# Final quantised feed-forward pass: centring, rounding and their semaphores redistributed over the Scalar, Vector and GpSimd engines

A Trainium2 kernel in raw Bass, reviewed for correctness before it was run.

## The reference

~~~python
import numpy as np
import jax
import jax.numpy as jnp
def _softmax(x, axis=-1):
    return jax.nn.softmax(x, axis=axis)
def _gelu(x):
    return jax.nn.gelu(x, approximate=True)
def _silu(x):
    return jax.nn.silu(x)
def _sigmoid(x):
    return jax.nn.sigmoid(x)
def _layernorm(x, axis=-1, eps=1e-05):
    m = jnp.mean(x, axis=axis, keepdims=True)
    v = jnp.var(x, axis=axis, keepdims=True)
    return (x - m) / jnp.sqrt(v + eps)
def _scatter_add(tgt, idx, src, axis=0):
    return tgt.at[idx].add(src)
def _segment_sum(src, seg, n):
    return jax.ops.segment_sum(src, seg, n)
kernel_name = 'mk_flamingo_gated_d2_seqx_r4_d2bd43'
def setup_inputs(seed: int=0):
    np.random.seed(seed)
    _w = jnp.asarray
    def _rec_inputs():
        import jax
        import jax.numpy as jnp
        _rk = jax.random.key(seed)
        x = -0.0002928 + 1 * jax.random.normal(jax.random.fold_in(_rk, 1), (128, 128, 256), jnp.float32)
        _lenS = 128 - jax.random.randint(jax.random.fold_in(_rk, 7), (128,), 0, max(1, 128 // 4) + 1, jnp.int32)
        _lenS2 = 128 - jax.random.randint(jax.random.fold_in(_rk, 8), (128,), 0, max(1, 128 // 4) + 1, jnp.int32)
        _ctx_1024P = jax.random.normal(jax.random.fold_in(_rk, 11), (128, 16, 256), jnp.float32)
        _ctx_1024c = jax.random.dirichlet(jax.random.fold_in(_rk, 511), 0.3 * jnp.ones((16,), jnp.float32), (128, 128))
        _ctx_1024t = jnp.einsum('bsk,bkd->bsd', _ctx_1024c, _ctx_1024P)
        _ctx_1024t = _ctx_1024t * jax.lax.rsqrt(jnp.mean(jnp.square(_ctx_1024t)) + 1e-12) * 0.953939
        ctx_1024 = -1.39393e-06 + 0.999914 * (_ctx_1024t + 0.3 * jax.random.normal(jax.random.fold_in(_rk, 611), (128, 128, 256), jnp.float32))
        _validS = jnp.arange(128)[None, :] < _lenS[:, None]
        _validS2 = jnp.arange(128)[None, :] < _lenS2[:, None]
        _causal = jnp.tril(jnp.ones((128, 128), dtype=bool))
        mask_BxSxS2_ik1 = jnp.where(jnp.broadcast_to(_validS2[:, None, :], (128, 128, 128)), 1, 0).astype(jnp.int32)
        _g = jax.random.normal(jax.random.fold_in(_rk, 9001), (2, 2), jnp.float32)
        _g = jnp.sign(_g) * jnp.maximum(jnp.abs(_g), 1.0) + (_g == 0) * 1.0
        g_xattn = _g[0]
        g_ffn = _g[1]
        return (x, ctx_1024, mask_BxSxS2_ik1, g_xattn, g_ffn)
    x, ctx_1024, mask_BxSxS2_ik1, g_xattn, g_ffn = _rec_inputs()
    def _L0_xattn_setup():
        import jax, jax.numpy as jnp
        import numpy as np
        HEADS = 16
        key = jax.random.key(seed)
        k1, k2, k3 = jax.random.split(key, 3)
        B, S, D = (2, 512, 256)
        return {'query': jax.random.normal(k1, (B, S, D), dtype=jnp.float32), 'key': jax.random.normal(k2, (B, S, D), dtype=jnp.float32), 'value': jax.random.normal(k3, (B, S, D), dtype=jnp.float32)}
    _L0_xattn_all = _L0_xattn_setup()
    _L0_xattn_in = {k: v for k, v in _L0_xattn_all.items() if k in ()}
    del _L0_xattn_all
    def _L0_ffn_setup():
        import jax, jax.numpy as jnp
        import numpy as np
        FEATURES = 256
        D_IN = 256
        def fp8_gemm_optimized(x, input_scale, kernel, kernel_scale):
            s_in = input_scale[0]
            s_k = kernel_scale[0]
            x_q = (x.astype(jnp.float32) / s_in).astype(jnp.float8_e4m3fn)
            k_q = (kernel.astype(jnp.float32) / s_k).astype(jnp.float8_e4m3fn)
            y = jnp.dot(x_q.astype(jnp.float32), k_q.astype(jnp.float32), preferred_element_type=jnp.float32)
            return y * (s_in * s_k)
        key = jax.random.key(seed)
        kx, kk, kb = jax.random.split(key, 3)
        x = jax.random.normal(kx, (4, 2048, D_IN), dtype=jnp.float32)
        limit = np.sqrt(6.0 / (D_IN + FEATURES)).astype(np.float32)
        kernel = jax.random.uniform(kk, (D_IN, FEATURES), dtype=jnp.float32, minval=-limit, maxval=limit).astype(jnp.bfloat16)
        input_scale = jnp.ones((1,), dtype=jnp.float32)
        kernel_scale = jnp.ones((1,), dtype=jnp.float32)
        bias = jnp.zeros((FEATURES,), dtype=jnp.bfloat16)
        return {'x': x, 'kernel': kernel, 'input_scale': input_scale, 'kernel_scale': kernel_scale, 'bias': bias}
    _L0_ffn_all = _L0_ffn_setup()
    _L0_ffn_in = {k: v for k, v in _L0_ffn_all.items() if k in ('kernel', 'input_scale', 'kernel_scale', 'bias')}
    del _L0_ffn_all
    def _L1_xattn_setup():
        import jax, jax.numpy as jnp
        import numpy as np
        INPUT_DIM = 256
        HEADS = 16
        D_K = INPUT_DIM // HEADS
        B, S = (4, 512)
        key = jax.random.key(seed)
        ks = jax.random.split(key, 12)
        scale = 1.0 / np.sqrt(INPUT_DIM)
        inp = {'q': jax.random.normal(ks[0], (B, S, INPUT_DIM), jnp.float32), 'k': jax.random.normal(ks[1], (B, S, INPUT_DIM), jnp.float32), 'v': jax.random.normal(ks[2], (B, S, INPUT_DIM), jnp.float32), 'mask': jax.random.randint(ks[3], (B, S, S), 0, 2, jnp.int32), 'Wq': jax.random.normal(ks[4], (INPUT_DIM, INPUT_DIM), jnp.float32) * scale, 'bq': jnp.zeros((INPUT_DIM,), jnp.float32), 'Wk': jax.random.normal(ks[5], (INPUT_DIM, INPUT_DIM), jnp.float32) * scale, 'bk': jnp.zeros((INPUT_DIM,), jnp.float32), 'Wv': jax.random.normal(ks[6], (INPUT_DIM, INPUT_DIM), jnp.float32) * scale, 'bv': jnp.zeros((INPUT_DIM,), jnp.float32), 'Wo': jax.random.normal(ks[7], (INPUT_DIM, INPUT_DIM), jnp.float32) * scale, 'bo': jnp.zeros((INPUT_DIM,), jnp.float32)}
        return inp
    _L1_xattn_all = _L1_xattn_setup()
    _L1_xattn_in = {k: v for k, v in _L1_xattn_all.items() if k in ('Wq', 'bq', 'Wk', 'bk', 'Wv', 'bv', 'Wo', 'bo')}
    del _L1_xattn_all
    def _L1_ffn_setup():
        import jax, jax.numpy as jnp
        import numpy as np
        EPS = 1e-05
        THRESHOLD = 0.7
        QMAX = 127.0
        def _fake_quant_act(x):
            scale = jnp.maximum(jnp.max(jnp.abs(x)), 1e-08) / QMAX
            q = jnp.round(jnp.clip(x / scale, -QMAX, QMAX)) * scale
            return x + jax.lax.stop_gradient(q - x)
        def _ternary_quant_weight(w):
            absw = jnp.abs(w)
            delta = THRESHOLD * jnp.mean(absw)
            mask = (absw > delta).astype(w.dtype)
            alpha = jnp.sum(absw * mask) / jnp.maximum(jnp.sum(mask), 1.0)
            wq = alpha * jnp.sign(w) * mask
            return w + jax.lax.stop_gradient(wq - w)
        key = jax.random.key(seed)
        k1, k2 = jax.random.split(key)
        B, S, D_IN, D_OUT = (4, 2048, 256, 256)
        x = jax.random.normal(k1, (B, S, D_IN), dtype=jnp.float32)
        weight = jax.random.normal(k2, (D_OUT, D_IN), dtype=jnp.float32) * np.sqrt(2.0 / D_IN)
        gamma = jnp.ones((D_IN,), dtype=jnp.float32)
        beta = jnp.zeros((D_IN,), dtype=jnp.float32)
        return {'x': x, 'weight': weight, 'gamma': gamma, 'beta': beta}
    _L1_ffn_all = _L1_ffn_setup()
    _L1_ffn_in = {k: v for k, v in _L1_ffn_all.items() if k in ('weight', 'gamma', 'beta')}
    del _L1_ffn_all
    return {'x': x, 'ctx_1024': ctx_1024, 'mask_BxSxS2_ik1': mask_BxSxS2_ik1, 'g_xattn': g_xattn, 'g_ffn': g_ffn, 'L0_ffn_kernel': _L0_ffn_in['kernel'], 'L0_ffn_input_scale': _L0_ffn_in['input_scale'], 'L0_ffn_kernel_scale': _L0_ffn_in['kernel_scale'], 'L0_ffn_bias': _L0_ffn_in['bias'], 'L1_xattn_Wq': _L1_xattn_in['Wq'], 'L1_xattn_bq': _L1_xattn_in['bq'], 'L1_xattn_Wk': _L1_xattn_in['Wk'], 'L1_xattn_bk': _L1_xattn_in['bk'], 'L1_xattn_Wv': _L1_xattn_in['Wv'], 'L1_xattn_bv': _L1_xattn_in['bv'], 'L1_xattn_Wo': _L1_xattn_in['Wo'], 'L1_xattn_bo': _L1_xattn_in['bo'], 'L1_ffn_weight': _L1_ffn_in['weight'], 'L1_ffn_gamma': _L1_ffn_in['gamma'], 'L1_ffn_beta': _L1_ffn_in['beta']}
def reference(x, ctx_1024, mask_BxSxS2_ik1, g_xattn, g_ffn, L0_ffn_kernel, L0_ffn_input_scale, L0_ffn_kernel_scale, L0_ffn_bias, L1_xattn_Wq, L1_xattn_bq, L1_xattn_Wk, L1_xattn_bk, L1_xattn_Wv, L1_xattn_bv, L1_xattn_Wo, L1_xattn_bo, L1_ffn_weight, L1_ffn_gamma, L1_ffn_beta):
    import jax
    import jax.numpy as jnp
    def _L0_xattn_ref(query, key, value):
        import jax, jax.numpy as jnp
        import numpy as np
        HEADS = 16
        B, S, D = query.shape
        H = HEADS
        dh = D // H
        q = query.reshape(B, S, H, dh)
        k = key.reshape(B, S, H, dh)
        v = value.reshape(B, S, H, dh)
        scale = 1.0 / jnp.sqrt(jnp.asarray(dh, dtype=query.dtype))
        scores = jnp.einsum('bqhd,bkhd->bhqk', q, k) * scale
        probs = jax.nn.softmax(scores, axis=-1)
        out = jnp.einsum('bhqk,bkhd->bqhd', probs, v)
        return out.reshape(B, S, D)
    def _L0_ffn_ref(x, kernel, input_scale, kernel_scale, bias):
        import jax, jax.numpy as jnp
        import numpy as np
        FEATURES = 256
        D_IN = 256
        def fp8_gemm_optimized(x, input_scale, kernel, kernel_scale):
            s_in = input_scale[0]
            s_k = kernel_scale[0]
            x_q = (x.astype(jnp.float32) / s_in).astype(jnp.float8_e4m3fn)
            k_q = (kernel.astype(jnp.float32) / s_k).astype(jnp.float8_e4m3fn)
            y = jnp.dot(x_q.astype(jnp.float32), k_q.astype(jnp.float32), preferred_element_type=jnp.float32)
            return y * (s_in * s_k)
        dtype = jnp.bfloat16
        x = x.astype(dtype)
        orig_shape = x.shape
        x2 = x.reshape(-1, x.shape[-1])
        y = fp8_gemm_optimized(x2, input_scale, kernel, kernel_scale)
        y = y.astype(dtype) + bias
        return y.reshape(orig_shape[:-1] + (FEATURES,))
    def _L1_xattn_ref(q, k, v, mask, Wq, bq, Wk, bk, Wv, bv, Wo, bo):
        import jax, jax.numpy as jnp
        import numpy as np
        INPUT_DIM = 256
        HEADS = 16
        D_K = INPUT_DIM // HEADS
        B, S = (4, 512)
        bs = q.shape[0]
        def proj(x, W, b):
            return (x @ W.T + b).reshape(bs, -1, HEADS, D_K).transpose(0, 2, 1, 3)
        qh, kh, vh = (proj(q, Wq, bq), proj(k, Wk, bk), proj(v, Wv, bv))
        scores = jnp.einsum('bhqd,bhkd->bhqk', qh, kh) / jnp.sqrt(jnp.float32(D_K))
        scores = jnp.where(mask[:, None] == 0, jnp.float32(-1000000000.0), scores)
        attn = jax.nn.softmax(scores, axis=-1)
        ctx = jnp.einsum('bhqk,bhkd->bhqd', attn, vh)
        concat = ctx.transpose(0, 2, 1, 3).reshape(bs, -1, INPUT_DIM)
        return concat @ Wo.T + bo
    def _L1_ffn_ref(x, weight, gamma, beta):
        import jax, jax.numpy as jnp
        import numpy as np
        EPS = 1e-05
        THRESHOLD = 0.7
        QMAX = 127.0
        def _fake_quant_act(x):
            scale = jnp.maximum(jnp.max(jnp.abs(x)), 1e-08) / QMAX
            q = jnp.round(jnp.clip(x / scale, -QMAX, QMAX)) * scale
            return x + jax.lax.stop_gradient(q - x)
        def _ternary_quant_weight(w):
            absw = jnp.abs(w)
            delta = THRESHOLD * jnp.mean(absw)
            mask = (absw > delta).astype(w.dtype)
            alpha = jnp.sum(absw * mask) / jnp.maximum(jnp.sum(mask), 1.0)
            wq = alpha * jnp.sign(w) * mask
            return w + jax.lax.stop_gradient(wq - w)
        mu = jnp.mean(x, axis=-1, keepdims=True)
        var = jnp.mean(jnp.square(x - mu), axis=-1, keepdims=True)
        xn = (x - mu) * jax.lax.rsqrt(var + EPS) * gamma + beta
        xq = _fake_quant_act(xn)
        wq = _ternary_quant_weight(weight)
        return jnp.einsum('bsi,oi->bso', xq, wq)
    x = x + jnp.tanh(g_xattn[0]) * _L0_xattn_ref(_layernorm(x, axis=-1), ctx_1024, ctx_1024)
    x = x + jnp.tanh(g_ffn[0]) * _L0_ffn_ref(_layernorm(x, axis=-1), L0_ffn_kernel, L0_ffn_input_scale, L0_ffn_kernel_scale, L0_ffn_bias)
    x = x + jnp.tanh(g_xattn[1]) * _L1_xattn_ref(_layernorm(x, axis=-1), ctx_1024, ctx_1024, mask_BxSxS2_ik1, L1_xattn_Wq, L1_xattn_bq, L1_xattn_Wk, L1_xattn_bk, L1_xattn_Wv, L1_xattn_bv, L1_xattn_Wo, L1_xattn_bo)
    x = x + jnp.tanh(g_ffn[1]) * _L1_ffn_ref(_layernorm(x, axis=-1), L1_ffn_weight, L1_ffn_gamma, L1_ffn_beta)
    return x
_drawn_inputs = setup_inputs
def setup_inputs(seed=0):
    import zlib
    import numpy as np
    out = dict(_drawn_inputs(seed))
    spreads = {'g_ffn': (-1.0, 0.2),
     'L0_ffn_bias': (0.0, 0.1),
     'L1_xattn_bq': (0.0, 0.515),
     'L1_xattn_bk': (0.0, 0.8),
     'L1_xattn_bv': (0.0, 0.1),
     'L1_xattn_bo': (0.0, 0.1),
     'L1_ffn_gamma': (1.0, 0.2),
     'L1_ffn_beta': (0.0, 0.1)}
    factors = {}
    for name, (base, spread) in spreads.items():
        noise = np.random.default_rng([zlib.crc32(name.encode()), seed]).standard_normal(out[name].shape)
        drawn = base * np.exp(spread * noise) if base else spread * noise
        out[name] = jnp.asarray(drawn.astype(out[name].dtype))
    for name, factor in factors.items():
        out[name] = (out[name] * factor).astype(out[name].dtype)
    return out
~~~

## The kernel before

This version passed the check below.

Parts that the change does not touch are left out, as marked.

~~~python
from contextlib import ExitStack
import concourse.bass as bass
from concourse import mybir
FP32 = mybir.dt.float32
BF16 = mybir.dt.bfloat16
I32 = mybir.dt.int32
U32 = mybir.dt.uint32
ALU = mybir.AluOpType
ACT = mybir.ActivationFunctionType
AX = mybir.AxisListType
P = 128
D = 256
H = 16
DH = D // H
G = 4
HG = H // G
DC = D // P
BLK = P // DH
SHIFT_ROW = 7 * DH
VW = DH + 1
RING = 4
UNROLL = 2 * RING
EPS = 1e-5
SCALE = float(DH) ** -0.5
MASKED = -float(2 ** 32)
ROUND = 1.5 * 2.0 ** 23
# ... lines 27 to 31 left out
EXPONENT = 0x7F800000
QMAX = 127.0
THRESHOLD = 0.7
def build(nc, x, ctx, mask, g_xattn, g_ffn, f8_kernel, in_scale, kernel_scale, f8_bias,
          wq, bq, wk, bk, wv, bv, wo, bo, w_tern, gamma, beta, out):
    NB = x.shape[0]
# ... lines 38 to 44 left out
    with stack:
        def sb(name, shape, dt):
            return stack.enter_context(nc.sbuf_tensor(name, shape, dt))
        def ps(name, shape, dt):
            return stack.enter_context(nc.psum_tensor(name, shape, dt))
        def sem(name):
            return stack.enter_context(nc.semaphore(name))
        X = sb("X", [P, NB * D], FP32)
# ... lines 53 to 73 left out
        QK = [sb(f"QK{n}", [P, G, 2, HG * DH], FP32) for n in range(RING)]
# ... lines 75 to 77 left out
        V = [sb(f"V{n}", [P, H, VW], FP32) for n in range(RING)]
        probs = [sb(f"probs{n}", [P, HG, P], FP32) for n in range(2)]
        U = [t[:, :, :, :].rearrange("p g w n -> p (g w n)").rearrange("p (c t) -> p c t", c=4) for t in QK]
        UM = [parts[n // 2][:, n % 2 * 16:n % 2 * 16 + 16, :, :].rearrange("p a b d -> p (a b d)").bitcast(FP32)
# ... lines 82 to 137 left out
        bank_exp = [exp_pair[:, n, :, :] for n in range(2)]
        bank_t = [ps(f"bank_t{n}", [P, 512], FP32) for n in range(2)]
        bank_o = ps("bank_o", [P, 512], FP32)
        bank_m = ps("bank_m", [P, 512], FP32)
        bank_tb = [b[:, :].bitcast(BF16) for b in bank_t]
        bank_mb = bank_m[:, :].bitcast(BF16)
        bank_xb = [b.rearrange("p h t -> p (h t)").bitcast(BF16) for b in bank_max]
# ... lines 145 to 193 left out
        attn_x = sem("attn_x")
        x_added = sem("x_added")
        fq_made = sem("fq_made")
        fq_T = sem("fq_T")
        fq_out = sem("fq_out")
        fy_made = sem("fy_made")
        slot_used = sem("slot_used")
        ctx_used = sem("ctx_used")
        mask_used = sem("mask_used")
        in_Td = sem("in_Td")
        in_out = sem("in_out")
        qk_made = sem("qk_made")
        v_proj = sem("v_proj")
        qkv_read = sem("qkv_read")
        last_T = sem("last_T")
        last_out = sem("last_out")
        qk_biased = sem("qk_biased")
        mask_Td = sem("mask_Td")
        mask_out = sem("mask_out")
        cn_made = sem("cn_made")
        cn_T = sem("cn_T")
        cn_out = sem("cn_out")
        y_made = sem("y_made")
        y_read = sem("y_read")
        last_normed = sem("last_normed")
        last_scaled = sem("last_scaled")
        c_centred = sem("c_centred")
        c_read = sem("c_read")
        c_scaled = sem("c_scaled")
        c_levels = sem("c_levels")
        scale_in = sem("scale_in")
        scale_all = sem("scale_all")
        x_done = sem("x_done")
        stored = [sem(f"stored{n}") for n in range(RING)]
        def head(n, which, h):
            return stk[n][:, which, h, :]
        def part(n, b, which=None):
            if which is None:
                return parts[n][:, :, b, :]
            v = parts[n][:, :, :, :].rearrange("p (g w h) b d -> p g w h b d", g=G, w=2)
            return v[:, :, which, :, b, :]
        def two(n, which, b):
            v = parts[n][:, :, :, :].rearrange("p (g w h) b d -> p g w h (b d)", g=G, w=2)
            return v[:, :, which, :, b * DH:(b + 2) * DH]
        def steps(run, lo, hi, first, last, engine, close=lambda: None):
            def outside(i):
                run(i, i % RING, lambda off: 0 <= i + off < NB)
                close()
            for i in range(lo, first):
                outside(i)
            with engine.Fori(first, last - UNROLL + 1, UNROLL) as i:
                for k in range(UNROLL):
                    run(i + k, (first + k) % RING, lambda off: True)
                close()
            for i in range(last, hi):
                outside(i)
        def steps_a(run, engine, close=lambda: None):
            def outside(i):
                run(i, i % UNROLL, lambda off: 0 <= i + off < NB)
                close()
            for i in range(A_LO, A_FIRST):
                outside(i)
            with engine.Fori(A_FIRST, A_LAST - UNROLL + 1, UNROLL) as i:
                for k in range(UNROLL):
                    run(i + k, (A_FIRST + k) % UNROLL, lambda off: True)
# ... lines 259 to 261 left out
        A_LO, A_HI, A_FIRST, A_LAST = -6, NB + 5, 6, 6 + (NB - 12) // UNROLL * UNROLL
        B_LO, B_HI, B_FIRST, B_LAST = -4, NB + 4, 4, 4 + (NB - 8) // UNROLL * UNROLL
        def xs(b):
            if isinstance(b, int):
                return X[:, b * D:(b + 1) * D]
# ... lines 267 to 276 left out
        def xs_pair(b):
            if isinstance(b, int):
                return X[:, b * D:(b + 2) * D]
            return X[:, bass.ds(b * D, 2 * D)]
        def steps_c(run, lo, hi, first, last, engine, close=lambda: None):
            def outside(i):
                run(i, i % RING, lambda off: 0 <= i + off < NB // 2)
                close()
            for i in range(lo, first):
                outside(i)
            with engine.Fori(first, last - RING + 1, RING) as i:
                for k in range(RING):
                    run(i + k, (first + k) % RING, lambda off: True)
# ... lines 290 to 292 left out
        C_FIRST, C_LAST = 4, 4 + (NB // 2 - 8) // RING * RING
        def col(t, b, w=1):
            return t[:, b:b + 1] if isinstance(b, int) else t[:, bass.ds(b, 1)]
        @block.sync
        def _(sp):
            for tile, src in ((gate[:, 0:2], rows(g_xattn)), (gate[:, 2:4], rows(g_ffn)),
# ... lines 299 to 303 left out
                              (gamma_bc[:, :], rows(gamma)), (beta_bc[:, :], rows(beta)),
                              *((gb_T[:, n, c:c + 1], v[c * P:(c + 1) * P].rearrange("(p a) -> p a", a=1))
                                for n, v in enumerate((gamma, beta)) for c in range(DC))):
                sp.dma_start(tile, src).then_inc(consts_in, 16)
# ... lines 308 to 310 left out
            def step_a(i, k, live):
# ... lines 312 to 317 left out
                if live(6):
                    sp.dma_start(xs(i + 6), at(x_d, i + 6)).then_inc(x_in[(k + 6) % UNROLL], 16)
            for i in range(A_LO, A_FIRST):
                step_a(i, i % UNROLL, lambda off, i=i: 0 <= i + off < NB)
# ... lines 322 to 346 left out
            sp.wait_ge(pass_ends[1], 5)
            def step_c(i, k):
                sp.wait_ge(x_done, 1)
                sp.sem_inc(x_done, -1)
# ... lines 351 to 354 left out
            for k in range(RING):
                sp.wait_ge(stored[k], 16 * (NB // 2 // RING))
        @block.gpsimd
        def _(pool):
# ... lines 359 to 388 left out
            def split_parts(k2, k4):
                pool.wait_ge(high_made, 1)
                pool.sem_inc(high_made, -1)
                nc.gpsimd.tensor_tensor(rest[:, :].rearrange("p (h d) -> p h d", d=DH),
                                        QK[k4][:, :, :, :].rearrange("p g w (h d) -> p (g w h) d", d=DH),
                                        part(k2, 0), ALU.subtract).then_inc(rest_made, 1)
            def split_low(k2):
                pool.wait_ge(mid_made, 1)
                pool.sem_inc(mid_made, -1)
                nc.gpsimd.tensor_tensor(part(k2, 2), rest[:, :].rearrange("p (h d) -> p h d", d=DH),
                                        part(k2, 1), ALU.subtract).then_inc(low_made, 1)
            def step_a(i, k, live):
                odd = k % 2 == 1
                if odd and live(-5):
                    pool.wait_ge(grid_made, 1)
                    pool.sem_inc(grid_made, -1)
                    mine(nc.gpsimd.tensor_tensor(a_t, a_t, a_e, ALU.add))
                    settle()
                    nc.gpsimd.tensor_tensor(ff_qq[:, :, :].rearrange("p b n -> p (b n)"), a_t, a_e, ALU.subtract)\
                      .then_inc(fq_made, 1)
                if live(1):
                    s = (k + 1) % RING
                    pool.wait_ge(in_out, 1)
                    pool.sem_inc(in_out, -1)
                    mine(nc.gpsimd.tensor_scalar(UM[s][:, :, 0, :], U[s], heads_eo[:, 0:1], 0.0, ALU.mult, ALU.add))
                    nc.gpsimd.tensor_scalar(UM[s][:, :, 1, :], U[s], heads_eo[:, 1:2], 0.0, ALU.mult, ALU.add)\
                      .then_inc(m_made, 1)
                    v_ins = nc.gpsimd.tensor_scalar(V[s][:, :, 0:DH], a_ctx[s].rearrange("p (h d) -> p h d", d=DH),
                                                    gate[:, 0:1], 0.0, ALU.mult, ALU.add)
                    if live(5):
                        mine(v_ins)
# ... lines 420 to 424 left out
                if live(-2):
                    pool.wait_ge(attn_x, 1)
                    pool.sem_inc(attn_x, -1)
                    pool.sem_inc(attn_read, 1)
                    nc.gpsimd.tensor_tensor(xs(i - 2), xs(i - 2), attn[:, :], ALU.add).then_inc(x_added, 1)
                if odd and (live(3) or live(-3)):
                    s = k // 2 % 2
                    pool.wait_ge(stats_made, 1)
                    pool.sem_inc(stats_made, -1)
                    mine(nc.gpsimd.tensor_tensor(a_var[:, :], a_stat[:, s, :, 1],
                                                 eps_col[:, 0:1].broadcast_to([P, 4]), ALU.add))
                    mine(nc.gpsimd.tensor_tensor(a_shift[:, s, :], zero_col[:, 0:1].broadcast_to([P, 4]),
                                                 a_stat[:, s, :, 0], ALU.subtract))
                    settle()
                    mine(nc.gpsimd.tensor_tensor(a_rstd[:, s, :], a_var[:, :],
                                                 eps_col[:, 1:2].broadcast_to([P, 4]), ALU.pow))
                    settle()
                    nc.gpsimd.tensor_tensor(a_shift[:, s, :], a_shift[:, s, :], a_rstd[:, s, :], ALU.mult)\
                      .then_inc(norm_made, 1)
            hand_back()
# ... lines 445 to 447 left out
            def step_b(i, k, live):
                if live(-3):
                    pool.wait_ge(fstats_made, 1)
                    pool.sem_inc(fstats_made, -1)
                    s = (k + 1) % 2
                    inverse_root(rstd_f[s][:, 0:1], rstd_f[s][:, 1:2], stat_f[s][:, 1:2]).then_inc(frstd_made, 1)
                if live(3):
                    pool.wait_ge(stats_made, 1)
                    pool.sem_inc(stats_made, -1)
                    s = (k + 3) % RING
                    inverse_root(rstd[s][:, 0:1], rstd[s][:, 1:2], stat[s][:, 1:2]).then_inc(rstd_made, 1)
                if live(-4):
                    pool.wait_ge(last_normed, 1)
                    pool.sem_inc(last_normed, -1)
                    mine(nc.gpsimd.tensor_tensor(ff_t[:, :], ff_t[:, :], gamma_bc[:, :], ALU.mult))
                    settle()
                    nc.gpsimd.tensor_tensor(ff_t[:, :], ff_t[:, :], beta_bc[:, :], ALU.add).then_inc(last_scaled, 1)
                if live(2):
                    split_parts(k % 2, k % 2)
                    mine(nc.gpsimd.tensor_tensor(xs(i + 2), xs(i + 2), bo_bc[:, :], ALU.add))
                    split_low(k % 2)
            steps(step_b, B_LO, B_HI, B_FIRST, B_LAST, pool, hand_back)
            pool.wait_ge(scale_in, 1)
            nc.gpsimd.partition_all_reduce(nmax[:, 1:2], nmax[:, 0:1], P, bass.bass_isa.ReduceOp.max)\
              .then_inc(scale_all, 1)
            pool.drain().then_inc(pass_ends[1], 1)
            pool.wait_ge(pass_ends[1], 5)
            def step_c(i, k, live):
                if live(-4):
                    pool.wait_ge(c_read, 1)
                    pool.sem_inc(c_read, -1)
                for n in range(2):
                    last = nc.gpsimd.tensor_scalar(c_x[k][:, n * D:(n + 1) * D], xs(2 * i + n), col(rstd4, 2 * i + n),
                                                   col(c_shift, 2 * i + n), ALU.mult, ALU.add)
                last.then_inc(c_centred, 1)
            steps_c(step_c, 0, NB // 2, C_FIRST, C_LAST, pool)
        @block.scalar
        def _(act):
            act.wait_ge(consts_in, 16 * 16)
            nc.scalar.activation(gate[:, :], gate[:, :], ACT.Tanh).then_inc(gates_made, 1)
            for n in range(4):
                act.wait_ge(set_w_T, n + 1)
                nc.scalar.activation(wT[n][:, :, :].rearrange("p c n -> p (c n)"), bank_t[n % 2][:, :], ACT.Copy)\
                  .then_inc(set_w_out, 1)
            act.wait_ge(set_w_T, 5)
            nc.scalar.activation(tern[:, :, :].rearrange("p c n -> p (c n)"), bank_t[0][:, :], ACT.Copy)\
              .then_inc(tern_made, 1)
            def copy_stack(k2, g, bank=None):
                act.wait_ge(stack_T, g + 1)
                bank = g % 2 if bank is None else bank
                nc.scalar.activation(stk[k2][:, :, g * HG:(g + 1) * HG, :].rearrange("p w h t -> p w (h t)"),
                                     bank_tb[bank].rearrange("p (w n) -> p w n", w=2), ACT.Copy).then_inc(stack_out, 1)
            def exp_group(g):
                act.wait_ge(scores, g + 1)
                nc.scalar.activation(probs[g % 2][:, :, :], bank_exp[g % 2][:, :, :], ACT.Exp,
                                     scale=SCALE).then_inc(probs_made, 1)
            def copy_shift():
                act.wait_ge(shift_Td, 1)
                act.sem_inc(shift_Td, -1)
                nc.scalar.activation(shift_T[:, :], bank_xb[0][0:2 * H, 0:P], ACT.Copy).then_inc(shift_out, 1)
            def copy_attn():
                act.wait_ge(attn_made, 1)
                act.sem_inc(attn_made, -1)
# ... lines 511 to 520 left out
            def exp_pair_of(n):
                act.wait_ge(scores, 1)
                act.sem_inc(scores, -1)
                nc.scalar.activation(a_probs[n], exp_pair[:, :, :, :].rearrange("p i h t -> p (i h) t"), ACT.Exp,
                                     scale=SCALE).then_inc(probs_made, 1)
            def normed(dst, b, s, n):
                return nc.scalar.activation(dst, xs(b), ACT.Identity, bias=a_shift[:, s, n:n + 1],
                                            scale=a_rstd[:, s, n:n + 1])
            def step_a(i, k, live):
                odd = k % 2 == 1
# ... lines 531 to 534 left out
                if live(1):
                    act.wait_ge(in_Td, 1)
                    act.sem_inc(in_Td, -1)
                    nc.scalar.activation(U[(k + 1) % RING].rearrange("p c t -> p (c t)"), bank_t[0][:, :], ACT.Copy)\
                      .then_inc(in_out, 1)
                if live(-1):
                    exp_pair_of(1)
                if odd and live(-5):
                    act.wait_ge(fq_T, 1)
                    act.sem_inc(fq_T, -1)
                    nc.scalar.activation(ff_qT2[:, :, :].rearrange("p c t -> p (c t)"), bank_tb[1][:, 4 * P:8 * P],
                                         ACT.Copy, scale=F8_UP).then_inc(fq_out, 1)
                if not odd and (live(2) or live(-4)):
                    act.wait_ge(norm_made, 1)
                    act.sem_inc(norm_made, -1)
                s = (k // 2 + 1) % 2
                if live(2):
                    normed(a_xn[k % 2], i + 2, s, 2 + k % 2).then_inc(xn_made, 1)
                if not odd and live(-4):
                    normed(ff_xy[:, 0, :], i - 4, s, 0)
                    normed(ff_xy[:, 1, :], i - 3, s, 1).then_inc(fx_made, 1)
                if live(-1):
                    exp_pair_of(0)
                if odd and live(-5):
                    act.wait_ge(fy_made, 1)
                    act.sem_inc(fy_made, -1)
                    nc.scalar.activation(a_y.rearrange("p b n -> p (b n)"), bank_m[:, :], ACT.Copy,
                                         scale=scales[:, 3:4]).then_inc(y_out, 1)
                if live(-1):
                    copy_attn()
# ... lines 565 to 567 left out
            def step_b(i, k, live):
                if live(2):
                    act.wait_ge(in_Td, 1)
                    act.sem_inc(in_Td, -1)
                    nc.scalar.activation(in_T[:, :, :].rearrange("p c t -> p (c t)"), bank_t[1][:, :], ACT.Copy)\
                      .then_inc(in_out, 1)
                if live(-1):
# ... lines 575 to 585 left out
                if live(1):
                    copy_stack((k + 1) % 2, 1, 0)
                if live(-2):
                    act.wait_ge(cn_T, 1)
                    act.sem_inc(cn_T, -1)
                    nc.scalar.activation(attn_nT.rearrange("p c t -> p (c t)"), bank_m[:, 0:D],
                                         ACT.Copy).then_inc(cn_out, 1)
                if live(2):
                    mid(k % 2)
                if live(-1):
                    exp_group(3)
                if live(0):
                    copy_shift()
                    act.wait_ge(mask_Td, 1)
                    act.sem_inc(mask_Td, -1)
                    nc.scalar.activation(mask_T[k % 2], bank_xb[1][:, 0:P], ACT.Copy).then_inc(mask_out, 1)
                if live(1):
                    copy_stack((k + 1) % 2, 2, 0)
                if live(-1):
                    act.sem_inc(scores, -G)
                    copy_attn()
                if live(1):
                    act.sem_inc(stack_T, -(G - 1))
            steps(step_b, B_LO, B_HI, B_FIRST, B_LAST, act)
            act.drain().then_inc(pass_ends[1], 1)
            act.wait_ge(pass_ends[1], 5)
            def step_c(i, k, live):
                act.wait_ge(fq_T, 1)
                act.sem_inc(fq_T, -1)
                for c in range(DC):
                    last = nc.scalar.activation(c_f[k % 2][:, c, :, :],
                                                bank_t[k % 2][:, :].rearrange("p (b c t) -> p c b t", b=2, c=DC)[:, c],
                                                ACT.Identity, bias=gb_T[:, 1, c:c + 1], scale=gb_T[:, 0, c:c + 1])
                    if c == 0 and live(4):
                        last.then_inc(c_read, 1)
                last.then_inc(fq_out, 1)
            steps_c(step_c, 0, NB // 2, C_FIRST, C_LAST, act)
        @block.vector
        def _(vec):
            own = [0]
            def mine(ins):
                own[0] += 1
                ins.then_inc(vec_own, 1)
                return own[0]
            def settle(n=None):
                vec.wait_ge(vec_own, own[0] if n is None else n)
            def hand_back():
                mine(vec.drain())
                vec.wait_ge(vec_own, own[0])
                vec.sem_inc(vec_own, -own[0])
                own[0] = 0
            v = nc.vector
            mine(v.memset(ones, 1.0))
            mine(v.memset(a_stat[:, :, :, :], 1.0))
            mine(v.memset(bank_o[:, :], 0.0))
            vec.wait_ge(consts_in, 16 * 16)
            mine(v.reciprocal(scales[:, 2:3], scales[:, 0:1]))
            mine(v.reciprocal(inv_sk[:, :], scales[:, 1:2]))
            mine(v.tensor_tensor(scales[:, 3:4], scales[:, 0:1], scales[:, 1:2], ALU.mult))
            settle()
            mine(v.tensor_scalar(scales[:, 3:4], scales[:, 3:4], 1.0 / (F8_UP * F8_DOWN), None, ALU.mult))
            vec.wait_ge(ident_made, 2)
            eo = identf[:, :].rearrange("p (a e d) -> p a e d", e=2, d=DH)
            for e in range(2):
                mine(v.tensor_reduce(heads_eo[:, e:e + 1], eo[:, :, e, :], axis=AX.XY, op=ALU.max))
            def round_f8(dst, t, e):
# ... lines 652 to 654 left out
                settle()
                mine(v.tensor_tensor(t, t, e, ALU.add))
                settle()
                return v.tensor_tensor(dst, t, e, ALU.subtract)
            for c in range(DC):
                mine(v.tensor_scalar(ff_t[:, :], f8_w[:, c, :], inv_sk[:, :], None, ALU.mult))
# ... lines 661 to 669 left out
                settle()
                mine(v.scalar_tensor_tensor(f8_w[:, c, :], ff_t[:, :], 0.0, attn[:, :], ALU.mult, ALU.add))
                settle()
            vec.wait_ge(weights_in, 16 * 5)
            wt = X[:, (NB - 2) * D:NB * D]
            absw = rest[:, :]
            mine(v.scalar_tensor_tensor(absw, wt, -1.0, wt, ALU.mult, ALU.max))
# ... lines 677 to 691 left out
            settle()
            v.tensor_tensor(wt, above, below, ALU.subtract).then_inc(tern_sum, 1)
            vec.wait_ge(tern_tot, 2)
            mine(v.tensor_scalar(nmax[:, 5:6], bank_m[:, 1:2], 1.0, None, ALU.max))
# ... lines 696 to 704 left out
            def normed(dst, b, mean, rs):
                return v.tensor_scalar(dst, xs(b), mean, rs, ALU.subtract, ALU.mult)
            def parts_copies(k2):
                def copy(dst, src, last):
# ... lines 709 to 730 left out
            def shift_low(n_hi):
                settle(n_hi)
                v.tensor_tensor(shift[:, H:2 * H], nmax[:, :], shift[:, 0:H], ALU.subtract).then_inc(shift_made, 1)
            bank_oh = bank_o[:, :].rearrange("p (h c) -> p h c", h=H)
            def attn_normed():
# ... lines 736 to 745 left out
            def step_a(i, k, live):
# ... lines 747 to 780 left out
                if live(0):
                    settle(n_hi)
                    v.tensor_tensor(sh_v[:, :, :, 1], nmax[:, :].rearrange("p (i b) -> p i b", i=4),
                                    sh_v[:, :, :, 0], ALU.subtract).then_inc(shift_made, 1)
                if live(-2):
                    settle(n_bn)
# ... lines 787 to 813 left out
            def step_b(i, k, live):
# ... lines 815 to 847 left out
                if live(-4):
                    vec.wait_ge(frstd_made, 1)
                    vec.sem_inc(frstd_made, -1)
                    mine(v.tensor_copy(col(rstd4, i - 4), rstd_f[here][:, 0:1]))
                    mine(v.tensor_copy(stat4[:, i - 4, :] if isinstance(i, int) else
                                       stat4[:, bass.ds(i - 4, 1), :].rearrange("p o n -> p (o n)"),
# ... lines 854 to 863 left out
                if live(3):
                    settle(n_all)
                    mine(v.tensor_scalar(mask_s[s3][:, 1:2], mask_s[s3][:, 0:1], -MASKED, MASKED, ALU.mult, ALU.add))
                    n_s = mine(v.tensor_scalar(mask_s[s3][:, 2:3], mask_s[s3][:, 0:1], -1.0, 1.0,
                                               ALU.mult, ALU.add))
                if live(2):
                    vec.wait_ge(qk_made, 1)
                    vec.sem_inc(qk_made, -1)
                    settle(n_bias)
                    mine(v.scalar_tensor_tensor(QK[here][:, :, 0, :], view(bank_m[:, 0:D]),
                                                mask_s[s2][:, 2:3], view(ff_e[:, :]), ALU.mult, ALU.add))
                    v.tensor_tensor(QK[here][:, :, 1, :], view(bank_m[:, D:2 * D]), view(bqk_bc[:, 1, :]), ALU.add)\
                     .then_inc(qk_biased, 1)
                if live(0):
# ... lines 878 to 881 left out
                if live(2):
                    vec.wait_ge(v_proj, 1)
                    vec.sem_inc(v_proj, -1)
                    v.tensor_tensor(V[s2][:, :, 0:DH], bank_t[1][:, 0:D].rearrange("p (h d) -> p h d", d=DH),
                                    bv_bc[:, :].rearrange("p (h d) -> p h d", d=DH), ALU.add).then_inc(qkv_read, 1)
                if live(0):
                    shift_low(n_hi)
# ... lines 889 to 895 left out
                if live(-4):
                    vec.wait_ge(last_scaled, 1)
                    vec.sem_inc(last_scaled, -1)
                    mine(v.tensor_reduce(col(absmax, i - 4), ff_t[:, :], axis=AX.X, op=ALU.max,
                                         apply_absolute_value=True))
                if live(1):
                    vec.wait_ge(last_T, 1)
                    vec.sem_inc(last_T, -1)
                    v.tensor_copy(stk[nxt][:, :, (G - 1) * HG:, :].rearrange("p w h t -> p w (h t)"),
                                  bank_tb[1].rearrange("p (w n) -> p w n", w=2)).then_inc(last_out, 1)
                if live(2):
                    vec.wait_ge(low_made, 1)
                    vec.sem_inc(low_made, -1)
                    copies = parts_copies(here)
                    for n in range(5):
                        copies[n]()
                    copies[5]().then_inc(parts_made, 1)
            steps(step_b, B_LO, B_HI, B_FIRST, B_LAST, vec, hand_back)
            v.tensor_reduce(nmax[:, 0:1], absmax[:, :], axis=AX.X, op=ALU.max).then_inc(scale_in, 1)
            vec.wait_ge(scale_all, 1)
            mine(v.tensor_scalar(nmax[:, 2:3], nmax[:, 1:2], 1e-8, 1.0 / QMAX, ALU.max, ALU.mult))
            settle()
            mine(v.reciprocal(nmax[:, 3:4], nmax[:, 2:3]))
            mine(v.tensor_tensor(nmax[:, 4:5], nmax[:, 2:3], alpha[:, :], ALU.mult))
            settle()
            mine(v.tensor_scalar(rstd4[:, :], rstd4[:, :], nmax[:, 3:4], None, ALU.mult))
            mine(v.tensor_scalar(gb_T[:, 1, :], gb_T[:, 1, :], nmax[:, 3:4], None, ALU.mult))
            settle()
            mine(v.scalar_tensor_tensor(c_shift[:, :], stat4[:, :, 0], -1.0, rstd4[:, :], ALU.mult, ALU.mult))
            hand_back()
            vec.drain().then_inc(pass_ends[1], 1)
            vec.wait_ge(pass_ends[1], 5)
            def c_step(i, k, live):
                if live(0):
                    vec.wait_ge(fq_out, 1)
                    vec.sem_inc(fq_out, -1)
                    v.tensor_scalar(c_qT[k % 2].rearrange("p c b t -> p (c b t)"),
                                    c_f[k % 2].rearrange("p c b t -> p (c b t)"), ROUND, ROUND, ALU.add, ALU.subtract)\
                     .then_inc(fq_made, 1)
                if live(-1):
                    vec.wait_ge(fy_made, 1)
                    vec.sem_inc(fy_made, -1)
                    v.scalar_tensor_tensor(xs_pair(2 * i - 2), bank_max[(k + 1) % 2].rearrange("p h t -> p (h t)"),
                                           nmax[:, 4:5], xs_pair(2 * i - 2), ALU.mult, ALU.add).then_inc(x_done, 1)
            steps_c(c_step, 0, NB // 2 + 1, C_FIRST, C_LAST, vec)
        @block.tensor
        def _(pe):
            pe.wait_ge(ident_made, 2)
            pe.wait_ge(weights_in, 16 * 5)
            mm = nc.tensor.matmul
            def weight_T(n):
                w = X[:, (NB - 10 + 2 * n) * D:(NB - 8 + 2 * n) * D]
                for ic in range(DC):
                    for oc in range(DC):
                        last = nc.tensor.transpose(
                            bank_t[n % 2][:, (ic * DC + oc) * P:(ic * DC + oc + 1) * P],
                            w[:, oc * D + ic * P:oc * D + (ic + 1) * P], identf[:, :])
                last.then_inc(set_w_T, 1)
            for n in range(4):
                if n >= 2:
                    pe.wait_ge(set_w_out, n - 1)
                weight_T(n)
            pe.wait_ge(tern_sum, 1)
            mm(bank_m[:, 0:1], ones, nmax[:, 0:1], start=True, stop=True).then_inc(tern_tot, 1)
            pe.wait_ge(tern_sum, 2)
            mm(bank_m[:, 1:3], ones, nmax[:, 3:5], start=True, stop=True).then_inc(tern_tot, 1)
            pe.wait_ge(set_w_out, 4)
            weight_T(4)
            pe.wait_ge(setup_done, 1)
            def max_group(k2, g, masked=None):
                if g >= 2:
                    pe.wait_ge(max_read, g - 1)
# ... lines 968 to 1049 left out
            def step_a(i, k, live):
# ... lines 1051 to 1079 left out
                if odd and live(-5):
                    pe.wait_ge(fq_made, 1)
                    pe.sem_inc(fq_made, -1)
                    for n in range(2 * DC):
                        last = nc.tensor.transpose(bank_tb[1][:, (4 + n) * P:(5 + n) * P],
                                                   ff_qq[:, n // DC, n % DC * P:(n % DC + 1) * P], ident[:, :])
                    last.then_inc(fq_T, 1)
                if live(0):
                    pe.wait_ge(max_read, 1)
# ... lines 1089 to 1099 left out
                if odd and live(-5):
                    pe.wait_ge(fq_out, 1)
                    pe.sem_inc(fq_out, -1)
                    for b in range(2):
# ... lines 1104 to 1112 left out
            def step_b(i, k, live):
# ... lines 1114 to 1168 left out
                if live(2):
                    for c in range(DC):
                        last = mm(bank_t[1][:, 0:D], in_T[:, DC + c, :], wvT[:, c, :],
                                  start=c == 0, stop=c == DC - 1)
                    last.then_inc(v_proj, 1)
# ... lines 1174 to 1186 left out
                    last.then_inc(cn_T, 1)
                if live(0):
                    shift_transpose()
                    nc.tensor.transpose(bank_xb[1][:, 0:P], mask_b[k % RING], ident[:, :])\
                      .then_inc(mask_Td, 1)
                if live(1):
                    stack_group(nxt, 3, 1, 0, last_T)
                if live(1):
                    stack_group(nxt, 2, 0, 2)
                if live(-1):
                    weigh_group(last4, 2)
                if live(-2):
                    pe.wait_ge(cn_out, 1)
                    pe.sem_inc(cn_out, -1)
                    for c in range(DC):
                        last = mm(bank_m[:, D:2 * D], attn_nT[:, c, :], woT[:, c, :], start=c == 0, stop=c == DC - 1)
                    last.then_inc(y_made, 1)
                if live(-1):
                    weigh_group(last4, 3)
                    pe.sem_inc(probs_made, -G)
            steps(step_b, B_LO, B_HI, B_FIRST, B_LAST, pe)
            pe.drain().then_inc(pass_ends[1], 1)
            pe.wait_ge(pass_ends[1], 5)
            def step_c(i, k, live):
                if live(1):
                    pe.wait_ge(c_centred, 1)
                    pe.sem_inc(c_centred, -1)
                    for n in range(2 * DC):
                        last = nc.tensor.transpose(bank_t[(k + 1) % 2][:, n * P:(n + 1) * P],
                                                   c_x[(k + 1) % RING][:, n * P:(n + 1) * P], identf[:, :])
                    last.then_inc(fq_T, 1)
                if live(0):
                    pe.wait_ge(fq_made, 1)
                    pe.sem_inc(fq_made, -1)
                    y = bank_max[k % 2].rearrange("p h t -> p (h t)")
                    for n in range(2 * DC):
                        last = mm(y[:, n // DC * D:(n // DC + 1) * D], c_qT[k % 2][:, n % DC, n // DC, :],
                                  tern[:, n % DC, :], start=n % DC == 0, stop=n % DC == DC - 1)
                    last.then_inc(fy_made, 1)
            steps_c(step_c, -1, NB // 2, C_FIRST, C_LAST, pe)
INPUTS = ['x', 'ctx_1024', 'mask_BxSxS2_ik1', 'g_xattn', 'g_ffn', 'L0_ffn_kernel', 'L0_ffn_input_scale',
          'L0_ffn_kernel_scale', 'L0_ffn_bias', 'L1_xattn_Wq', 'L1_xattn_bq', 'L1_xattn_Wk', 'L1_xattn_bk',
          'L1_xattn_Wv', 'L1_xattn_bv', 'L1_xattn_Wo', 'L1_xattn_bo', 'L1_ffn_weight', 'L1_ffn_gamma',
          'L1_ffn_beta']
def kernel(**inputs):
    import numpy as np
    import concourse.bacc as bacc
    from concourse.bass_utils import run_bass_kernel_spmd
    nc = bacc.Bacc("TRN2", target_bir_lowering=False, num_devices=1)
    arrays, args = {}, []
    for name in INPUTS:
        a = np.ascontiguousarray(inputs[name])
        arrays[f"in_{name}"] = a
        args.append(nc.dram_tensor(f"in_{name}", a.shape, mybir.dt.from_np(a.dtype), kind="ExternalInput").ap())
    shape = arrays["in_x"].shape
    args.append(nc.dram_tensor("out_y", shape, FP32, kind="ExternalOutput").ap())
# ... lines 1243 to 1246 left out
~~~

## The change

The last pass normalises each pair of row blocks, transposes it, applies gamma and beta, rounds to the int8 grid, multiplies by the ternary weight and adds the result to `X`. The change takes the two centring operations off GpSimd: ScalarE now centres the first block of a pair and VectorE the second, each two pairs ahead. GpSimd takes the rounding of `c_f` into `c_qT` in exchange. PE waits on two semaphores, `c_centred` and `c_centred_v`, and `c_read` goes because both producers are held back by waits they already make.

~~~diff
--- before.py
+++ after.py
@@ -217,9 +217,9 @@
         y_read = sem("y_read")
         last_normed = sem("last_normed")
         last_scaled = sem("last_scaled")
         c_centred = sem("c_centred")
-        c_read = sem("c_read")
+        c_centred_v = sem("c_centred_v")
         c_scaled = sem("c_scaled")
         c_levels = sem("c_levels")
         scale_in = sem("scale_in")
         scale_all = sem("scale_all")
@@ -471,17 +471,17 @@
             nc.gpsimd.partition_all_reduce(nmax[:, 1:2], nmax[:, 0:1], P, bass.bass_isa.ReduceOp.max)\
               .then_inc(scale_all, 1)
             pool.drain().then_inc(pass_ends[1], 1)
             pool.wait_ge(pass_ends[1], 5)
-            def step_c(i, k, live):
-                if live(-4):
-                    pool.wait_ge(c_read, 1)
-                    pool.sem_inc(c_read, -1)
-                for n in range(2):
-                    last = nc.gpsimd.tensor_scalar(c_x[k][:, n * D:(n + 1) * D], xs(2 * i + n), col(rstd4, 2 * i + n),
-                                                   col(c_shift, 2 * i + n), ALU.mult, ALU.add)
-                last.then_inc(c_centred, 1)
-            steps_c(step_c, 0, NB // 2, C_FIRST, C_LAST, pool)
+            def step_c(k):
+                pool.wait_ge(fq_out, 1)
+                pool.sem_inc(fq_out, -1)
+                nc.gpsimd.tensor_scalar(c_qT[k % 2].rearrange("p c b t -> p (c b t)"),
+                                        c_f[k % 2].rearrange("p c b t -> p (c b t)"), ROUND, ROUND,
+                                        ALU.add, ALU.subtract).then_inc(fq_made, 1)
+            with pool.Fori(0, NB // 2 - RING + 1, RING):
+                for k in range(RING):
+                    step_c(k)
         @block.scalar
         def _(act):
             act.wait_ge(consts_in, 16 * 16)
             nc.scalar.activation(gate[:, :], gate[:, :], ACT.Tanh).then_inc(gates_made, 1)
@@ -609,18 +609,20 @@
             steps(step_b, B_LO, B_HI, B_FIRST, B_LAST, act)
             act.drain().then_inc(pass_ends[1], 1)
             act.wait_ge(pass_ends[1], 5)
             def step_c(i, k, live):
-                act.wait_ge(fq_T, 1)
-                act.sem_inc(fq_T, -1)
-                for c in range(DC):
-                    last = nc.scalar.activation(c_f[k % 2][:, c, :, :],
-                                                bank_t[k % 2][:, :].rearrange("p (b c t) -> p c b t", b=2, c=DC)[:, c],
-                                                ACT.Identity, bias=gb_T[:, 1, c:c + 1], scale=gb_T[:, 0, c:c + 1])
-                    if c == 0 and live(4):
-                        last.then_inc(c_read, 1)
-                last.then_inc(fq_out, 1)
-            steps_c(step_c, 0, NB // 2, C_FIRST, C_LAST, act)
+                if live(2):
+                    nc.scalar.activation(c_x[(k + 2) % RING][:, 0:D], xs(2 * i + 4), ACT.Identity,
+                                         bias=col(c_shift, 2 * i + 4), scale=col(rstd4, 2 * i + 4))                      .then_inc(c_centred, 1)
+                if live(0):
+                    act.wait_ge(fq_T, 1)
+                    act.sem_inc(fq_T, -1)
+                    for c in range(DC):
+                        last = nc.scalar.activation(c_f[k % 2][:, c, :, :],
+                                                    bank_t[k % 2][:, :].rearrange("p (b c t) -> p c b t", b=2, c=DC)[:, c],
+                                                    ACT.Identity, bias=gb_T[:, 1, c:c + 1], scale=gb_T[:, 0, c:c + 1])
+                    last.then_inc(fq_out, 1)
+            steps_c(step_c, -2, NB // 2, C_FIRST, C_LAST, act)
         @block.vector
         def _(vec):
             own = [0]
             def mine(ins):
@@ -925,20 +927,17 @@
             hand_back()
             vec.drain().then_inc(pass_ends[1], 1)
             vec.wait_ge(pass_ends[1], 5)
             def c_step(i, k, live):
-                if live(0):
-                    vec.wait_ge(fq_out, 1)
-                    vec.sem_inc(fq_out, -1)
-                    v.tensor_scalar(c_qT[k % 2].rearrange("p c b t -> p (c b t)"),
-                                    c_f[k % 2].rearrange("p c b t -> p (c b t)"), ROUND, ROUND, ALU.add, ALU.subtract)\
-                     .then_inc(fq_made, 1)
                 if live(-1):
                     vec.wait_ge(fy_made, 1)
                     vec.sem_inc(fy_made, -1)
                     v.scalar_tensor_tensor(xs_pair(2 * i - 2), bank_max[(k + 1) % 2].rearrange("p h t -> p (h t)"),
                                            nmax[:, 4:5], xs_pair(2 * i - 2), ALU.mult, ALU.add).then_inc(x_done, 1)
-            steps_c(c_step, 0, NB // 2 + 1, C_FIRST, C_LAST, vec)
+                if live(2):
+                    v.tensor_scalar(c_x[(k + 2) % RING][:, D:2 * D], xs(2 * i + 5), col(rstd4, 2 * i + 5),
+                                    col(c_shift, 2 * i + 5), ALU.mult, ALU.add).then_inc(c_centred_v, 1)
+            steps_c(c_step, -2, NB // 2 + 1, C_FIRST, C_LAST, vec)
         @block.tensor
         def _(pe):
             pe.wait_ge(ident_made, 2)
             pe.wait_ge(weights_in, 16 * 5)
@@ -1210,8 +1209,10 @@
             def step_c(i, k, live):
                 if live(1):
                     pe.wait_ge(c_centred, 1)
                     pe.sem_inc(c_centred, -1)
+                    pe.wait_ge(c_centred_v, 1)
+                    pe.sem_inc(c_centred_v, -1)
                     for n in range(2 * DC):
                         last = nc.tensor.transpose(bank_t[(k + 1) % 2][:, n * P:(n + 1) * P],
                                                    c_x[(k + 1) % RING][:, n * P:(n + 1) * P], identf[:, :])
                     last.then_inc(fq_T, 1)
~~~

## The check

The check is the build for the chip, then a run in the instruction-level simulator with its race detector on. The run must end, and the outputs must be finite and agree with the reference within bounds. The ways it can end:

A. it passes
B. a data race: two accesses to the same memory (SBUF, PSUM or DRAM) that nothing orders, a PSUM bank conflict among them
C. a semaphore race: a wait that different increments can meet, or an increment or clear that is not ordered with a wait and can change what the wait sees
D. deadlock or hang: instructions wait on each other for ever, whether the build finds the cycle, the simulator stops, or the run times out
E. NaN or inf turns up in an output or on the way
F. wrong values: finite, but they differ from the reference by more than the check allows
G. a read of memory that was never written or still holds another tile's data, or an access out of bounds
H. the build refuses the kernel: no space, an operand or instruction that the hardware rules do not allow, or a check of the builder such as low-precision accumulation
I. the chip stops the program with an error

## The review, before the run

Numbers: NB = 128, so there are 64 pairs. `C_FIRST` is 4 and `C_LAST` is 60. Pair j uses `c_x[j%4]` and `bank_t`, `c_f`, `c_qT`, `bank_max` at `[j%2]`.

**Counts.**
- ScalarE runs steps -2..63. `live(2)` gives 64 `c_centred` increments, and `live(0)` gives 64 waits on `fq_T` and 64 `fq_out`.
- VectorE gives 64 `c_centred_v` and 64 `x_done` over steps -2..64.
- GpSimd runs `Fori(0, 61, 4)` times four, so 64 trips.
- PE takes 64 of each. Each semaphore has one producer in this pass. Start-up has no cycle: pairs 0 to 2 are centred before VectorE first waits on `fy_made`.

**`c_x`.** ScalarE writes pair i+2 at step i, after waiting for `fq_T` of pair i-1, so the transposes of pair i-2 from that slot are done. VectorE writes its half after `fy_made` of pair i-1, which PE issues later still. Safe without `c_read`.

**`c_f`, `c_qT`, `bank_t`.** PE transposes pair i+2 at step i+1, after waiting for `fq_made` of pair i at step i. That covers GpSimd's read of `c_f`, and through `fq_out` the ScalarE read of `bank_t`. Rewriting `c_qT` for pair i+2 follows `fq_T` of pair i+2, issued after the matmuls of pair i. Safe.

**`X`, `rstd4`, `c_shift`.** The statistics are final before `pass_ends[1]` reaches 5. The update of pair j in `X` follows both centring reads through PE and `fy_made`. Safe.

**`bank_max`, the least trusted place.** PE writes pair i into `bank_max[k % 2]`. VectorE must first have read pair i-2 from that bank, in the `scalar_tensor_tensor` of its step i-1.

Before the change VectorE itself raised `fq_made` for pair i, at step i, after that read. PE's `pe.wait_ge(fq_made, 1)` therefore also said that the bank was free. Now GpSimd raises `fq_made`, and its chain is `fq_out` from ScalarE, `fq_T` from PE. VectorE is not in it.

In the steady state another edge replaces it. At step i PE first waits `c_centred_v` for pair i+1. VectorE raises that at step i-1, after the `live(-1)` block that reads pair i-2. For i = 62 this means pair 63, raised at VectorE step 61 after the read of pair 60. Ordered.

At i = 63 the edge is missing. PE's `live(1)` asks for 64 < 64, so it skips both centring waits. The last `c_centred_v` came from VectorE step 61, but pair 61 is read from `bank_max[1]` at step 62. PE then waits only for `fq_made` of pair 63 and its matmuls overwrite `bank_max[1]`. The only signal after the read of pair 61 is `x_done`, which goes to SP. No chain leads from that read to the matmuls of pair 63.

In time the read probably finishes first, since transposes, two activations and a GpSimd rounding lie between. The values would then be right. A detector that goes by ordering should still report the PE write against the VectorE read, in one PSUM bank. The Trainium skill's page "PSUM — Partial Sum Buffer" says that such accesses are not arbitrated and that software must order them by semaphore.

**Build and operands.** ScalarE now takes register-held columns as `bias` and `scale`. GpSimd already did so for its pointer scalars, and ScalarE already reads `xs` with a register offset. GpSimd reading `c_f` needs it in SBUF; its definition is not shown, so a small doubt remains. The odd spacing before `.then_inc(c_centred, 1)` is on one line and is valid.

**Numerics.** ScalarE's multiply-add rounds once where GpSimd may have rounded twice. At most rare one-level flips follow. The rounded integers lie near ±127 and are exact in bf16. The add and subtract of `ROUND` is the same arithmetic on GpSimd.

Chances: A 15, B 73, C 3, D 2, E 0, F 2, G 1, H 4, I 0.

Forecast: B.

## The result

The version failed with a data race.

~~~text
PsumBankConflict: PSUM bank conflict (core 0): PE WRITE(bank_max) and the earlier DVE READ(bank_max) both use PSUM bank 1, partitions 0-31, and nothing orders them: the earlier instruction is DVE instruction #6140 and engine PE is only synchronized with DVE instructions through #6139. Two engines may not access one 2048-byte PSUM bank within the same 32-partition quadrant at the same time, reads included and whether or not their bytes overlap (here partitions 0-127 on DVE and 0-127 on PE): the bank is one single-ported RAM per partition and the hardware does not arbitrate. On trn2 the NEFF runs to completion and NRT reports TRAINIUM_NC_ERROR_TYPE_PSUM_COLLISION (NRT_EXEC_COMPLETED_WITH_ERR, code 1004), a colliding read can return corrupted data and a colliding Activation or DVE write is mostly dropped; measured for every pairing of a PE write, an Activation read or write and a DVE read or write in one block, clean across quadrants and across banks. Order the two with a semaphore wait, or put them on different banks. (neuron-cc's scheduler fences such pairs, in a pass concourse does not run; Tile serializes the accesses to each PSUM bank.)
Prior Instruction I-5742 : DVE TensorScalarPtr out=[dt.float32@X_set+31232:[[32768, 128], [1, 512]]] in=[dt.float32@bank_max_set+512:[[1024, 128], [1, 512]], dt.float32@nmax_set+4:[[16, 128], [1, 1]], dt.float32@X_set+31232:[[32768, 128], [1, 512]]] op0=AluOpType.mult reverse0=False op1=AluOpType.add reverse1=False apply_transpose=False is_tensor_scalar_addr=False is_scalar_tensor_tensor=True is_tensor_tensor_scan=False negate_second_output=False  update:S[x_done]++1
Current Instruction I-10218 :  PE Matmult out=[dt.float32@bank_max_set+512:[[1024, 128], [1, 256]]] in=[dt.bfloat16@tern_set:[[512, 128], [1, 256]], dt.bfloat16@stk1_set+2560:[[4096, 128], [1, 128]]] start_tensor_calc=True stop_tensor_calc=False tile_size=(128, 128) tile_position=(0, 0) 
~~~

## The repair

A later version passed the same check. Against the failing version:

~~~diff
--- before.py
+++ after.py
@@ -134,18 +134,19 @@
         mask_s = [sb(f"mask_s{n}", [P, 3], FP32) for n in range(RING)]
         max_pair = ps("bank_max", [P, 2, HG, P], FP32)
         exp_pair = ps("bank_exp", [P, 2, HG, P], FP32)
         bank_max = [max_pair[:, n, :, :] for n in range(2)]
         bank_exp = [exp_pair[:, n, :, :] for n in range(2)]
         bank_t = [ps(f"bank_t{n}", [P, 512], FP32) for n in range(2)]
         bank_o = ps("bank_o", [P, 512], FP32)
         bank_m = ps("bank_m", [P, 512], FP32)
         bank_tb = [b[:, :].bitcast(BF16) for b in bank_t]
+        bank_y = [b.rearrange("p h t -> p (h t)") for b in bank_max + bank_exp]
         bank_mb = bank_m[:, :].bitcast(BF16)
         bank_xb = [b.rearrange("p h t -> p (h t)").bitcast(BF16) for b in bank_max]
         scratch = stk[0][:, :, :, :].rearrange("p w h t -> p (w h t)").bitcast(FP32)
         ones = stk[1][:, :, :, :].rearrange("p w h t -> p (w h t)").bitcast(FP32)[:, 0:P]
         block = stack.enter_context(nc.Block())
         consts_in = sem("consts_in")
         weights_in = sem("weights_in")
         ident_made = sem("ident_made")
         gates_made = sem("gates_made")
@@ -925,19 +926,19 @@
             settle()
             mine(v.scalar_tensor_tensor(c_shift[:, :], stat4[:, :, 0], -1.0, rstd4[:, :], ALU.mult, ALU.mult))
             hand_back()
             vec.drain().then_inc(pass_ends[1], 1)
             vec.wait_ge(pass_ends[1], 5)
             def c_step(i, k, live):
                 if live(-1):
                     vec.wait_ge(fy_made, 1)
                     vec.sem_inc(fy_made, -1)
-                    v.scalar_tensor_tensor(xs_pair(2 * i - 2), bank_max[(k + 1) % 2].rearrange("p h t -> p (h t)"),
+                    v.scalar_tensor_tensor(xs_pair(2 * i - 2), bank_y[(k + 3) % RING],
                                            nmax[:, 4:5], xs_pair(2 * i - 2), ALU.mult, ALU.add).then_inc(x_done, 1)
                 if live(2):
                     v.tensor_scalar(c_x[(k + 2) % RING][:, D:2 * D], xs(2 * i + 5), col(rstd4, 2 * i + 5),
                                     col(c_shift, 2 * i + 5), ALU.mult, ALU.add).then_inc(c_centred_v, 1)
             steps_c(c_step, -2, NB // 2 + 1, C_FIRST, C_LAST, vec)
         @block.tensor
         def _(pe):
             pe.wait_ge(ident_made, 2)
             pe.wait_ge(weights_in, 16 * 5)
@@ -1213,19 +1214,19 @@
                     pe.wait_ge(c_centred_v, 1)
                     pe.sem_inc(c_centred_v, -1)
                     for n in range(2 * DC):
                         last = nc.tensor.transpose(bank_t[(k + 1) % 2][:, n * P:(n + 1) * P],
                                                    c_x[(k + 1) % RING][:, n * P:(n + 1) * P], identf[:, :])
                     last.then_inc(fq_T, 1)
                 if live(0):
                     pe.wait_ge(fq_made, 1)
                     pe.sem_inc(fq_made, -1)
-                    y = bank_max[k % 2].rearrange("p h t -> p (h t)")
+                    y = bank_y[k % RING]
                     for n in range(2 * DC):
                         last = mm(y[:, n // DC * D:(n // DC + 1) * D], c_qT[k % 2][:, n % DC, n // DC, :],
                                   tern[:, n % DC, :], start=n % DC == 0, stop=n % DC == DC - 1)
                     last.then_inc(fy_made, 1)
             steps_c(step_c, -1, NB // 2, C_FIRST, C_LAST, pe)
 INPUTS = ['x', 'ctx_1024', 'mask_BxSxS2_ik1', 'g_xattn', 'g_ffn', 'L0_ffn_kernel', 'L0_ffn_input_scale',
           'L0_ffn_kernel_scale', 'L0_ffn_bias', 'L1_xattn_Wq', 'L1_xattn_bq', 'L1_xattn_Wk', 'L1_xattn_bk',
           'L1_xattn_Wv', 'L1_xattn_bv', 'L1_xattn_Wo', 'L1_xattn_bo', 'L1_ffn_weight', 'L1_ffn_gamma',
           'L1_ffn_beta']
~~~

## Which parts matter

Each of these was run through the same check:

- only the part of the repair at lines 143 to 143 (from `bank_mb = bank_m[:, :].bitcast(BF16)`) of the failing version: failed with a data race, as before
- the repair without its part at lines 934 to 934 (from `v.scalar_tensor_tensor(xs_pair(2 * i - 2), bank_max[(k + 1) % 2].rearr`) of the failing version: gave wrong values ("output 0 (128, 128, 256): relative error 5.360e-01 (under 2e-2 is asked for); farthest at (5, 53, 181): -13.222325325012207 for 1.676832914352417")
- the repair without its part at lines 1222 to 1222 (from `y = bank_max[k % 2].rearrange("p h t -> p (h t)")`) of the failing version: failed with a data race, as before

## Why

The fault is in `bank_max`, at the last pair of the final pass. `X_set` rows hold 32768 elements, so NB is 128 and the pass has 64 pairs. Pair j was written by PE into `bank_max[j % 2]`, so pairs 61 and 63 share `bank_max[1]`.

The tool's prior instruction is the VectorE `scalar_tensor_tensor`. Its output `X_set+31232` is 31232 / 256 = block 122, which is pair 61. It reads `bank_max_set+512`, which is `bank_max[1]`. The current instruction is a PE matmul into the same bank, and the next odd pair to write there is 63.

Before the change VectorE raised `fq_made` itself. At its step 63 it did so after the read of pair 61, made in its step 62. PE's `pe.wait_ge(fq_made, 1)` for pair 63 therefore also reported the bank free, though nothing named that duty. The change gave the rounding, and with it `fq_made`, to GpSimd. Its chain is `fq_T` from PE, `fq_out` from ScalarE, `fq_made` from GpSimd, and VectorE is not in it.

In earlier trips the new `c_centred_v` covers the gap. At step i PE waits for pair i+1's increment, which VectorE raises in its step i-1 after reading pair i-2.

At i = 63, `if live(1):` asks whether 64 is below 64, so PE skips that wait. The last `c_centred_v` increment VectorE raised is for pair 63, in its step 61. The read of pair 61 comes in step 62, and afterwards only `x_done` is raised, which SP waits for. PE's knowledge of VectorE thus stops just short of the read, as the message says: "only synchronized with DVE instructions through #6139" against "#6140".

The repair adds `bank_y`, four views over `bank_max + bank_exp`. PE writes `bank_y[k % RING]`, and VectorE reads `bank_y[(k + 3) % RING]`, which is pair i-1 at step i. Pair 63 now reuses the bank of pair 59. VectorE reads pair 59 in step 60, before it raises `c_centred_v` for pairs 62 and 63, and PE takes both before writing pair 63. `bank_exp` is free, because every engine waits for `pass_ends[1]` to reach 5 before the last pass. This cures the fault: the access now has a real order, which was there to be used once reuse is four pairs apart.

The runs of parts agree:
- The alias line alone failed as before, since it only names memory.
- Without the PE line, PE still writes pair 63 over `bank_max[1]`, and VectorE's `bank_y[1]` is that same bank: the same race.
- Without the VectorE line the race is gone, but the values are wrong. Pairs with j % 4 equal to 2 or 3 sit in `bank_exp` while VectorE reads `bank_max`, which holds an older pair. The farthest error, at first index 5, is in pair 2 if blocks follow the first axis of `x`.

So the PE and VectorE lines are needed together, and the alias serves them. The removal of `c_read`, the ScalarE centring and the GpSimd operands were not touched by the repair and have no part in the fault.

The evidence does not settle whether two banks with an explicit semaphore, raised by VectorE after its read and waited for by PE before the matmuls, would also pass. That was not run.

## On a chip

It could do harm if the accesses overlap in time, or if the PE write came before the read, which would then take values of pair 63 for pair 61. The skill page on PSUM says the hardware does not arbitrate: an overlapping PE write and VectorE read of one bank and quadrant ends with status 1004, and the read mostly returns wrong data. Once the matmuls of pair 61 release the read, the write still has to wait for the transposes of pair 63, two activations and a GpSimd rounding, and nothing shown says whether the two would overlap or change places.

## The review in hindsight

The review was right in letter, bank and pair. The deciding step was to ask what `fq_made` had proved while VectorE raised it, and to find that "VectorE is not in it" once GpSimd did.

It then did not stop at the steady state, where `c_centred_v` replaces the lost edge. It worked out i = 62 as ordered and i = 63 as not, because `live(1)` switches off in the last step. The tool's `X_set+31232` is block 122, the pair 61 that the review had named.

Its doubt about GpSimd reading `c_f` was closed by the repaired version, which keeps that operand and passed. Its remark that the values would probably still come out right was not tested: the check stopped at the race.

## What to carry to other kernels

When work moves to another engine, list everything its semaphore proved while the old engine raised it, including reads the old engine had finished beforehand. A PSUM bank can be kept safe by such an edge without any line naming it. Check any replacing edge at the first and last trips too, where a guard such as `live(1)` can drop the wait while the writes go on. When buffers are rotated more widely, writer and reader must change index together: one side alone left the race or gave wrong values.
